# A change to a kernel

A Trainium2 kernel in raw Bass. Each change is traced through the code before it is run; then its result is given, and at the end why.

## The inputs

From the reference program:

~~~python
kernel_name = 'mk_lm_tower_d1_tok_ids256_r4_1cde92'
~~~

The reference program's inputs, by name, type and shape:

~~~text
x: int32 [64, 128]
L0_tok_freq_bands: float32 [32]
L0_tok_w1: float32 [64, 128]
L0_tok_b1: float32 [128]
L0_tok_gamma: float32 [128]
L0_tok_beta: float32 [128]
L0_tok_w2: float32 [128, 64]
L0_tok_b2: float32 [64]
L0_attn_in_proj_w: float32 [644, 64]
L0_attn_conv_w: float32 [384, 1, 4]
L0_attn_conv_b: float32 [384]
L0_attn_dt_bias: float32 [4]
L0_attn_A_log: float32 [4]
L0_attn_D: float32 [4]
L0_attn_norm_w: float32 [256]
L0_attn_out_proj_w: float32 [64, 256]
L0_ffn_Wg: float32 [8, 64]
L0_ffn_bg: float32 [8]
L0_ffn_W1: float32 [8, 256, 64]
L0_ffn_b1: float32 [8, 256]
L0_ffn_W2: float32 [8, 64, 256]
L0_ffn_b2: float32 [8, 64]
~~~

## The kernel

This version passes the check below. Parts that the changes do not touch are left out, as marked.

~~~python
from contextlib import ExitStack
import numpy as np
import concourse.bass as bass
from concourse import mybir
F32 = mybir.dt.float32
F16 = mybir.dt.float16
I32 = mybir.dt.int32
U32 = mybir.dt.uint32
ALU = mybir.AluOpType
ACT = mybir.ActivationFunctionType
AX = mybir.AxisListType
NSEQ, T = 64, 128
D, HID = 64, 128
NF = 32
DI, NH, HD, NS, KW = 256, 4, 64, 64, 4
NXBC = DI + 2 * NS
NIN = DI + NXBC + NH
E, EH = 8, 256
GB = 4
NG = NSEQ // GB
GT = GB * T
NK = 3 * NF + 1
PAD = 3
SW = PAD + T + 1
NQ = 2 * E
LN_EPS = 1e-5
WSCALE = 256.0
MASKED = -1e30
NCH = 4
NP = E // 2
def constants():
# ... lines 32 to 36 left out
    dft[:, 0] = np.tile(cos, (1, 3))
    dft[:, 1] = np.tile(-sin, (1, 3))
# ... lines 39 to 45 left out
    return {
# ... lines 47 to 51 left out
        "iota": np.tile(np.arange(E, dtype=np.float32), (128, 1)),
    }
def build(nc, inp, out):
    with ExitStack() as ctx:
        def sb(name, shape, dt=F32):
            return ctx.enter_context(nc.sbuf_tensor(name, shape, dt))
        def sem(name):
            return ctx.enter_context(nc.semaphore(name))
        bank = [ctx.enter_context(nc.psum_tensor(f"bank{i}", [128, 512], F32)) for i in range(8)]
# ... lines 61 to 89 left out
        bg = sb("bg", [128, E])
        ew1_hi = sb("ew1_hi", [128, E * EH], F16)
        ew1_lo = sb("ew1_lo", [128, E * EH], F16)
        eb1 = sb("eb1", [128, NQ])
        ew2 = sb("ew2", [128, NQ, D])
# ... lines 95 to 106 left out
        coef = sb("coef", [NK, NSEQ])
        h = sb("h", [128, NG, GB, 2, D])
        ut_parts = sb("ut_parts", [128, NSEQ, SW], F16)
        ut_pair = sb("ut_pair", [128, NSEQ, SW], F16)
# ... lines 111 to 125 left out
        cs_dram = nc.dram_tensor("cs_dram", [NSEQ * NH, T], F32).ap()
        csb = sb("csb", [128, GB * NH, T])
        dec = sb("dec", [128, GB, NH, T])
# ... lines 129 to 156 left out
        share_dram = nc.dram_tensor("share_dram", [E, GT], F32).ap()
# ... lines 158 to 161 left out
        res = sb("res", [128, GB, D])
        ew1 = dec[:, :, :, :].rearrange("p b h t -> p (b h t)")
        csb_flat = csb[:, :, :].rearrange("p a t -> p (a t)")
        win = csb_flat[:, 0:NIN]
# ... lines 166 to 173 left out
        mixer_loaded = sem("mixer_loaded")
        bigloaded = sem("bigloaded")
        poolset = sem("poolset")
        utset = sem("utset")
# ... lines 178 to 181 left out
        mix_weights = sem("mix_weights")
        scaled = sem("scaled")
        expert_weights = sem("expert_weights")
        spec_ps = sem("spec_ps")
        m2_ready = sem("m2_ready")
# ... lines 187 to 289 left out
        big_loads = [
# ... lines 291 to 298 left out
            (bg[:, :], inp["bg"].partition_broadcast(128)),
            (ew1[0:D, :], inp["ew1T"]), (ew1[D:128, :], inp["ew1T"]),
            (eb1[:, :], inp["eb1"].rearrange("e (j p) -> p (e j)", j=2)),
            (ew2[:, :, :], inp["ew2T"].rearrange("(q p) d -> p q d", p=128)),
            (eb2[:, :], inp["eb2"].rearrange("(p e) d -> (e d) p", e=2)),
        ]
        NIDS, NTOKEN, NMIXER, NBIG = len(ids_loads), len(token_loads), len(mixer_loads), len(big_loads)
        DVE_TURNS = [1, 3, 5, 7, 9]
        def half(q):
            return 2 * (2 * (q // 4) + q % 2) + (q % 4) // 2
        def hid_done(q, f):
            on_act = [t for t in range(NQ) if t not in DVE_TURNS]
            done, turns = (hid_dve, DVE_TURNS) if q in DVE_TURNS else (hid_act, on_act)
            return done, len(turns) * f + (turns.index(q) + 1)
        def live(g):
            return not isinstance(g, int) or 0 <= g < NG
        def at(k, n):
            return isinstance(k, int) and k == n
        def after(g, n):
            return not isinstance(g, int) or g >= n
        def stretch(eng, step, lead, unroll, end, steps, extra={}):
            def written_out(k):
                step(k, k % unroll)
                if k in extra:
                    extra[k]()
            for k in range(lead):
                written_out(k)
            with eng.Fori(0, (end - lead) // unroll) as i:
                for s in range(unroll):
                    step(i * unroll + (lead + s), (lead + s) % unroll)
            for k in range(end, steps):
                written_out(k)
        def half_cols(a):
            return slice(a * NSEQ * NH // 2, (a + 1) * NSEQ * NH // 2)
        def down_bank(k, p):
            return bank[p if p >= 2 and at(k, NG + 1) else 6 + p % 2]
        T_LEAD, T_END, T_STEPS = 6, 12, NG + 5
        L_LEAD, L_STEPS = 4, NG + 3
        @block.sync
        def _(sp_):
            for dst, src in ids_loads:
                sp_.dma_start(dst, src, allow_slow_non_contiguous=True).then_inc(ids_loaded, 16)
            for dst, src in token_loads:
                sp_.dma_start(dst, src, allow_slow_non_contiguous=True).then_inc(token_loaded, 16)
            for dst, src in mixer_loads:
                sp_.dma_start(dst, src, allow_slow_non_contiguous=True).then_inc(mixer_loaded, 16)
            sp_.wait_ge(bias_zeroed, 1)
            sp_.dma_start(bias_row[D - 1:D, :], inp["convb"].rearrange("(a c) -> a c", a=1)) \
               .then_inc(bias_loaded, 16)
            def save_sums(a):
                sp_.wait_ge(csT_ready, a + 1)
                sp_.dma_start(cs_dram[a * 128:(a + 1) * 128, :], csT[:, a, :]).then_inc(cs_saved, 16)
                sp_.wait_ge(cs_saved, 16 * (a + 1))
            save_sums(0)
            def step(k, slot):
                m, f, r = k, k - 2, k - 4
                if at(k, 3):
                    save_sums(1)
                if live(m):
                    if after(m, 1):
                        sp_.wait_ge(exponent_ready, m * GB)
                    sp_.dma_start(csb[:, :, :], cs_dram[bass.ts(m, GB * NH), :].partition_broadcast(128)) \
                       .then_inc(csb_loaded, 16)
                if live(r):
                    sp_.wait_ge(res_ready, r + 1)
                    sp_.dma_start(out[bass.ts(r, GB)].rearrange("b t d -> t b d"), res[:, :, :]) \
                       .then_inc(stored, 16)
                if live(f):
                    sp_.wait_ge(combT_ready, f + 1)
                    if after(f, 1):
                        sp_.wait_ge(share_loaded, 32 * f)
                    sp_.dma_start(share_dram, combT[:, :]).then_inc(share_saved, 16)
                    if after(f, 1):
                        sp_.wait_ge(prod_ready, NP * f)
                    sp_.wait_ge(share_saved, 16 * f + 16)
                    for e in range(2):
                        sp_.dma_start(share[e * D:(e + 1) * D, :, :],
                                      share_dram.rearrange("(p e) t -> e p t", e=2)[e].partition_broadcast(D)) \
                           .then_inc(share_loaded, 16)
            stretch(sp_, step, L_LEAD, 1, NG, L_STEPS + 1)
            sp_.wait_ge(stored, 16 * NG)
        @block.gpsimd
        def _(pool):
            pool.memset(mhalf_w[:, :], -0.5).then_inc(poolc, 1)
            pool.memset(coef[:, :], 1.0).then_inc(poolset, 1)
            pool.memset(mhalf[:, :], -0.5).then_inc(poolc, 1)
            pool.memset(wz_lo[:, :], 0.0).then_inc(poolset, 1)
            pool.memset(bias_row[:, :], 0.0).then_inc(bias_zeroed, 1)
            pool.memset(ut_parts[:, :, 0:PAD], 0.0).then_inc(utset, 1)
            pool.memset(ut_pair[:, :, 0:PAD + 1], 0.0).then_inc(utset, 1)
            pool.memset(udup[:, :, :, :, D - 1:D], 1.0).then_inc(const_rows, 1)
            pool.wait_ge(m2_ready, 1)
            pool.wait_ge(poolc, 2)
            def inverse(c):
                cols = bass.ts(c, NSEQ // NCH)
                pool.tensor_tensor(inv[:, cols], m2[:, cols], mhalf_w[:, cols], ALU.pow).then_inc(inv_ready, 1)
            inverse(0)
            def step(k, slot):
                w, f, c = k, k - 1, k - 3
                ws, fs, cs_ = slot, (slot - 1) % 2, (slot - 1) % 2
                if live(w):
                    if isinstance(w, int):
                        pool.wait_ge(coef_ready, w // (NG // NCH) + 1)
                    if after(w, 2):
                        pool.wait_ge(h_ps, w - 1)
                    pool.tensor_tensor(wsc[:, ws], w1c[:, None, :].to_broadcast([NK, GB, HID]),
                                       coef[:, bass.ts(w, GB), None].to_broadcast([NK, GB, HID]),
                                       ALU.mult).then_inc(wsc_ready, 1)
                if isinstance(k, int) and k < NCH - 1:
                    inverse(k + 1)
                if live(c):
                    pool.wait_ge(h1_ready, c + 1)
                    if after(c, 2):
                        pool.wait_ge(ssq2_ready, c - 1)
                    pool.tensor_tensor(csq[:, cs_], h[:, c, :, 1, :], h[:, c, :, 1, :], ALU.mult) \
                        .then_inc(csq_ready, 1)
                if live(f):
                    pool.wait_ge(var1_ready, f + 1)
                    if after(f, 2):
                        pool.wait_ge(hn_ready, f - 1)
                    pool.tensor_tensor(rstd1[:, fs], var1[:, fs], mhalf[:, :], ALU.pow).then_inc(rstd1_ready, 1)
                if live(c):
                    pool.wait_ge(var2_ready, c + 1)
                    if after(c, 2):
                        pool.wait_ge(u_ready, c - 1)
                    pool.tensor_tensor(rstd2[:, cs_], var2[:, cs_], mhalf[:, :], ALU.pow).then_inc(rstd2_ready, 1)
                if at(k, 3):
                    pool.wait_ge(bigloaded, 16 * NBIG)
                    pool.tensor_tensor(dskip_eye[:, :, :], ident[:, None, :].to_broadcast([128, NH, T]),
                                       dskip[:, :, None].to_broadcast([128, NH, T]), ALU.mult).then_inc(skip_ready, 1)
                    pool.memset(ones[:, :], 1.0).then_inc(poolset, 1)
                    pool.memset(euler[:, :], float(np.e)).then_inc(poolc, 1)
                    pool.wait_ge(scaled, 2)
                    pool.tensor_tensor(ew1_lo[:, :], ew1[:, :], ew1_hi[:, :], ALU.subtract) \
                        .then_inc(expert_weights, 1)
            stretch(pool, step, T_LEAD, 2, T_END, T_STEPS)
            def lstep(k, slot):
                m, o, f, r = k, k - 1, k - 2, k - 3
                def skip(b):
                    if live(m):
                        pool.wait_ge(mix_ready, GB * m + (b + 1))
                        pool.tensor_tensor(dec[:, b], dec[:, b], dskip_eye[:, :, :], ALU.add).then_inc(skip_ready, 1)
                def add_pair(p):
                    if live(f) and not at(k, NG + 1):
                        pool.wait_ge(prod_ready, NP * f + (p + 1))
                        if p > 1:
                            pool.wait_ge(acc_sum, (NP - 1) * f + (p - 1))
                        pool.tensor_tensor(prod[:, 0, :], prod[:, 0, :], prod[:, p, :], ALU.add) \
                            .then_inc(acc_sum, 1)
                if live(r) and not at(k, L_STEPS - 1):
                    pool.wait_ge(prod_ready, NP * r + NP)
                    pool.wait_ge(acc_sum, (NP - 1) * r + (NP - 2))
                    if after(r, 1):
                        pool.wait_ge(out_ps, r)
                    pool.tensor_tensor(acc[:, :], prod[:, 0, :], prod[:, NP - 1, :], ALU.add).then_inc(acc_sum, 1)
                if live(f):
                    pool.wait_ge(gap_ready, f + 1)
                    pool.tensor_tensor(egap[:, :], euler[:, :], gap[:, :], ALU.pow).then_inc(egap_ready, 1)
                if live(o):
                    pool.wait_ge(ysq_ready, o + 1)
                    if after(o, 1):
                        pool.wait_ge(yssq_ps, o)
                    pool.tensor_tensor(ysum[:, :], ysq[:, 0, :], ysq[:, 1, :], ALU.add).then_inc(ysum_ready, 1)
                if live(o):
                    pool.wait_ge(yvar_ready, o + 1)
                    pool.tensor_tensor(yrstd[:, :], yvar[:, :], mhalf[:, :], ALU.pow).then_inc(yrstd_ready, 1)
                skip(0)
                skip(1)
                skip(2)
                if live(o):
                    pool.wait_ge(h2_ready, o + 1)
                    pool.tensor_tensor(hsq2[:, :, :], h[:, o, :, 1, :], h[:, o, :, 1, :], ALU.mult) \
                        .then_inc(hsq2_ready, 1)
                skip(3)
                if live(o):
                    pool.wait_ge(var3_ready, o + 1)
                    pool.tensor_tensor(rstd3[:, :], var3[:, :], mhalf[:, :], ALU.pow).then_inc(rstd3_ready, 1)
                add_pair(1)
                add_pair(2)
            stretch(pool, lstep, L_LEAD, 1, NG, L_STEPS)
        @block.scalar
        def _(act):
            for dst, src in big_loads:
                act.dma_start(dst, src, allow_slow_non_contiguous=True).then_inc(bigloaded, 16)
            act.wait_ge(token_loaded, 16 * NTOKEN)
            def step(k, slot):
                f, b, d = k - 1, k - 2, k - 4
                fs, bs = (slot - 1) % 2, slot
                if live(f):
                    act.wait_ge(h_ps, f + 1)
                    if after(f, 2):
                        act.wait_ge(var1_ready, f - 1)
                    for j in range(GB):
                        ins = act.activation(hsq[:, fs, j, :], bank[fs][:, j * T:(j + 1) * T], ACT.Square,
                                             accum_out=ssq1[:, fs, j:j + 1])
                    ins.then_inc(ssq1_ready, 1)
                if live(b):
                    act.wait_ge(hnT_ps, b + 1)
                    if after(b, 2):
                        act.wait_ge(h1_ps, b - 1)
                    act.activation(gel[:, bs, :], bank[2 + bs][:, :], ACT.Gelu, bias=beta[:, :],
                                   scale=gamma[:, :]).then_inc(gel_ready, 1)
                if live(d):
                    act.wait_ge(uT_ps, d + 1)
                    act.wait_ge(utset, 2)
                    uT = bank[5][:, :].rearrange("p (b t) -> p b t", b=GB)
                    act.activation(ut_pair[D:128, bass.ts(d, GB), PAD + 1:PAD + T + 1], uT[D:128], ACT.Copy) \
                       .then_inc(uhi_ready, 1)
                    act.activation(ut_parts[0:D, bass.ts(d, GB), PAD:PAD + T], uT[0:D], ACT.Copy) \
                       .then_inc(uhi_ready, 1)
                if live(d):
                    act.wait_ge(uhi_ready, 2 * d + 2)
                    act.activation(ut_pair[0:D, bass.ts(d, GB), PAD:PAD + T],
                                   ut_parts[0:D, bass.ts(d, GB), PAD:PAD + T], ACT.Copy).then_inc(pair_ready, 1)
                if at(k, 2):
                    act.wait_ge(bigloaded, 16 * NBIG)
                    act.activation(ew1[:, :], ew1[:, :], ACT.Copy, scale=WSCALE).then_inc(scaled, 1)
                    act.wait_ge(scaled, 1)
                    act.activation(ew1_hi[:, :], ew1[:, :], ACT.Copy).then_inc(scaled, 1)
            def soft_exp(a):
                if a == 0:
                    act.activation(aneg[:, :], aneg[:, :], ACT.Exp).then_inc(aexp, 1)
                act.wait_ge(sp_dve, 3 * a + 1)
                act.activation(sp[1][:, half_cols(a)], sp[1][:, half_cols(a)], ACT.Exp).then_inc(sp_act, 1)
            def soft_ln(a):
                act.wait_ge(sp_dve, 3 * a + 2)
                act.activation(sp[0][:, half_cols(a)], sp[2][:, half_cols(a)], ACT.Ln).then_inc(sp_act, 1)
            stretch(act, step, T_LEAD, 2, T_END, T_STEPS, {13: lambda: soft_exp(0), 14: lambda: soft_ln(0)})
            def lstep(k, slot):
                m, o, f = k, k - 1, k - 2
                def relu(q):
                    if live(f):
                        act.wait_ge(hid_ps, NQ * f + (q + 1))
                        if q >= 4 or after(f, 1):
                            act.wait_ge(down_done, NQ * f + (q - 3))
                        act.activation(hid[:, q % 4, :], bank[4 + q % 2][:, :], ACT.Relu,
                                       bias=eb1[:, half(q):half(q) + 1]) \
                           .then_inc(hid_act, 1)
                def silu_x(i):
                    if i == 0 and after(m, 2):
                        act.wait_ge(y_ps, 2 * m - 2)
                    act.wait_ge(x_ps, 2 * m + (i + 1))
                    act.activation(xs[:, slot, 2 * i:2 * i + 2].rearrange("p b h d -> p (b h d)"), bank[2 * i][:, :],
                                   ACT.Silu, scale=1.0 / WSCALE).then_inc(xs_ready, 1)
                def silu_z(i):
                    act.wait_ge(z_ps, 2 * m + (i + 1))
                    if i == 0 and after(m, 1):
                        act.wait_ge(yg_ready, 2 * m)
                    act.activation(zs[:, i, :], bank[3 - i][:, :], ACT.Silu, scale=1.0 / WSCALE) \
                       .then_inc(zs_ready, 1)
                def decay(b):
                    if live(m):
                        act.wait_ge(exponent_ready, GB * m + (b + 1))
                        act.activation(dec[:, b], dec[:, b], ACT.Exp).then_inc(decay_ready, 1)
                if live(m):
                    silu_x(0)
                if live(m):
                    silu_z(0)
                    silu_x(1)
                if live(o):
                    act.wait_ge(yg_ready, 2 * o + 2)
                    if after(o, 1):
                        act.wait_ge(ysum_ready, o)
                    act.activation(ysq[:, :, :], yg[:, :, :], ACT.Square).then_inc(ysq_ready, 1)
                relu(0)
                if live(m):
                    act.wait_ge(bc_ps, m + 1)
                    if after(m, 1):
                        act.wait_ge(g_ps, m)
                    act.activation(bT[:, :], bank[0][0:NS, :], ACT.Silu,
                                   scale=1.0 / WSCALE).then_inc(bc_ready, 1)
                    act.activation(cT[:, :], bank[0][NS:128, :], ACT.Silu,
                                   scale=1.0 / WSCALE).then_inc(bc_ready, 1)
                relu(2)
                if live(f):
                    act.wait_ge(combT_ps, f + 1)
                    if after(f, 1):
                        act.wait_ge(share_saved, 16 * f)
                    act.activation(combT[:, :], bank[1][0:E, :], ACT.Copy).then_inc(combT_ready, 1)
                relu(4)
                if live(m):
                    silu_z(1)
                relu(6)
                for b in range(GB):
                    decay(b)
                if at(k, 0):
                    soft_exp(1)
                    soft_ln(1)
                relu(8)
                relu(10)
                relu(11)
                relu(12)
                relu(13)
                relu(14)
                relu(15)
            stretch(act, lstep, L_LEAD, 2, NG, L_STEPS)
        @block.vector
        def _(dve):
            count = [0]
            def link(ins):
                count[0] += 1
                ins.then_inc(dvec, 1)
                dve.wait_ge(dvec, count[0])
            dve.wait_ge(ids_loaded, 16 * NIDS)
            dve.tensor_copy(idsf[:, :], ids[:, :]).then_inc(ids_ready, 1)
            link(dve.tensor_reduce(rowsum[0:NK, 0:1], w1x[:, :], AX.X, ALU.add))
# ... lines 605 to 616 left out
            def coefficients(c):
                cols = bass.ts(c, NSEQ // NCH)
                dve.wait_ge(inv_ready, c + 1)
                link(dve.tensor_tensor(im2[0:NF, cols], m2[0:NF, cols], zero[0:NF, cols], ALU.subtract))
                link(dve.scalar_tensor_tensor(coef[0:NF, cols], im2[0:NF, cols], freq[:, :], inv[0:NF, cols],
                                              ALU.mult, ALU.mult))
                link(dve.tensor_tensor(coef[NF:2 * NF, cols], im[NF:2 * NF, cols], inv[NF:2 * NF, cols], ALU.mult))
                link(dve.tensor_tensor(re[2 * NF:, cols], re[2 * NF:, cols], inv[2 * NF:, cols], ALU.mult))
                dve.tensor_tensor(coef[2 * NF:3 * NF, cols], re[2 * NF:, cols], zero[2 * NF:, cols], ALU.add) \
                   .then_inc(coef_ready, 1)
# ... lines 627 to 634 left out
            def input_weights():
                dve.wait_ge(mixer_loaded, 16 * NMIXER)
                link(dve.tensor_tensor(win[:, :], win[:, :], wlast[:, :], ALU.subtract))
                link(dve.tensor_scalar(win[:, :], win[:, :], WSCALE, None, ALU.mult))
                dve.wait_ge(poolset, 2)
                for d0, s0, n in ((0, 0, DI), (DI, DI + NXBC, NH)):
                    link(dve.tensor_copy(wz_hi[:, d0:d0 + n], win[:, s0:s0 + n]))
                    link(dve.tensor_tensor(wz_lo[0:D, d0:d0 + n], win[0:D, s0:s0 + n], wz_hi[0:D, d0:d0 + n],
                                           ALU.subtract))
                dve.sem_inc(dt_weights, 1)
            def conv_weights(j):
                tap = taps[:, KW - 1 - j, :]
                link(dve.tensor_tensor(tap, win[:, DI:DI + NXBC], tap, ALU.mult))
                if j == 0:
                    dve.wait_ge(bias_loaded, 16)
                    link(dve.scalar_tensor_tensor(tap, bias_row[:, :], WSCALE, tap, ALU.mult, ALU.add))
                link(dve.tensor_copy(wc_hi[:, j, :], tap))
                rows = slice(0, D) if j % 2 == 0 else slice(D, 128)
                link(dve.tensor_tensor(wc_lo[rows, j // 2, :], tap[rows], wc_hi[rows, j, :], ALU.subtract))
                dve.sem_inc(mix_weights, 1)
            def late_weights():
                dve.wait_ge(bigloaded, 16 * NBIG)
                for a in range(2):
                    link(dve.tensor_scalar(wo[:, a, 0, :], wo[:, a, 0, :], normw[:, a:a + 1], None, ALU.mult))
                    link(dve.tensor_reduce(rowsum[:, 0:1], wo[:, a, 0, :], AX.X, ALU.add))
                    link(dve.tensor_scalar(rowsum[:, 1:2], rowsum[:, 0:1], -1.0 / D, None, ALU.mult))
                    link(dve.tensor_scalar(wo[:, a, 1, :], wo[:, a, 0, :], rowsum[:, 1:2], None, ALU.add))
                link(dve.tensor_scalar(wg[:, :], wg[:, :], WSCALE, None, ALU.mult))
                link(dve.tensor_copy(wg_hi[:, :], wg[:, :]))
                link(dve.tensor_tensor(wg_lo[:, :], wg[:, :], wg_hi[:, :], ALU.subtract))
                link(dve.tensor_scalar(eb1[:, :], eb1[:, :], WSCALE, None, ALU.mult))
                link(dve.tensor_scalar(ew2[:, :, :], ew2[:, :, :], 1.0 / WSCALE, None, ALU.mult))
                dve.sem_inc(expert_weights, 1)
            def step(k, slot):
                f, b, c, d, e = k - 1, k - 2, k - 3, k - 4, k - 5
                fs, bs, cs_, ds_ = (slot - 1) % 2, slot, (slot - 1) % 2, slot
                if live(b):
                    dve.wait_ge(rstd1_ready, b + 1)
                    if after(b, 2):
                        dve.wait_ge(hnT_ps, b - 1)
                    dve.tensor_tensor(hn[:, bs], bank[bs][:, :].rearrange("p (b c) -> p b c", b=GB),
                                      rstd1[:, bs, :, None].to_broadcast([128, GB, HID]),
                                      ALU.mult).then_inc(hn_ready, 1)
                if live(c):
                    dve.wait_ge(h1_ps, c + 1)
                    dve.tensor_tensor(h[:, c], bank[4][:, :].rearrange("p (b i d) -> p b i d", b=GB, i=2),
                                      b2x[:, None, :, :].to_broadcast([128, GB, 2, D]), ALU.add) \
                       .then_inc(h1_ready, 1)
                if live(d):
                    dve.wait_ge(rstd2_ready, d + 1)
                    if after(d, 2):
                        dve.wait_ge(uT_ps, d - 1)
                    dve.tensor_tensor(udup[:, ds_, :, :, 0:D - 1],
                                      h[:, d, :, 1, None, 0:D - 1].to_broadcast([128, GB, 2, D - 1]),
                                      rstd2[:, ds_, :, None, None].to_broadcast([128, GB, 2, D - 1]),
                                      ALU.mult).then_inc(u_ready, 1)
                if live(f):
                    dve.wait_ge(ssq1_ready, f + 1)
                    dve.tensor_scalar(var1[:, fs], ssq1[:, fs], 1.0 / HID, LN_EPS, ALU.mult, ALU.add) \
                       .then_inc(var1_ready, 1)
                if live(c):
                    dve.wait_ge(csq_ready, c + 1)
                    dve.tensor_reduce(ssq2[:, cs_], csq[:, cs_], AX.X, ALU.add).then_inc(ssq2_ready, 1)
                    dve.wait_ge(ssq2_ready, c + 1)
                    dve.tensor_scalar(var2[:, cs_], ssq2[:, cs_], 1.0 / D, LN_EPS, ALU.mult, ALU.add) \
                       .then_inc(var2_ready, 1)
                if live(e):
                    dve.wait_ge(dt_ps, e + 1)
                    dve.tensor_scalar(dt[:, bass.ts(e, GB * NH)], bank[6][:, 0:GB * NH], 1.0 / WSCALE, None,
                                      ALU.mult).then_inc(dt_copied, 1)
                if live(d):
                    uT = bank[5][:, :].rearrange("p (b t) -> p b t", b=GB)
                    dve.wait_ge(uhi_ready, 2 * d + 1)
                    dve.tensor_tensor(ut_parts[D:128, bass.ts(d, GB), PAD:PAD + T], uT[D:128],
                                      ut_pair[D:128, bass.ts(d, GB), PAD + 1:PAD + T + 1], ALU.subtract) \
                       .then_inc(ulo_ready, 1)
                if isinstance(k, int) and k < NCH - 1:
                    coefficients(k + 1)
                if at(k, 1):
                    input_weights()
                if isinstance(k, int) and 2 <= k < 2 + KW:
                    conv_weights(k - 2)
            def soft_start(a):
                dve.wait_ge(dt_copied, NG // 2 * (a + 1))
                v = dt[:, half_cols(a)].rearrange("p (b h) -> p b h", h=NH)
                link(dve.tensor_tensor(v, v, dtbias[:, None, :].to_broadcast([128, NSEQ // 2, NH]), ALU.add))
                dve.scalar_tensor_tensor(sp[1][:, half_cols(a)], dt[:, half_cols(a)], -1.0, dt[:, half_cols(a)],
                                         ALU.mult, ALU.min).then_inc(sp_dve, 1)
            def soft_middle(a):
                dve.wait_ge(sp_act, 2 * a + 1)
                dve.tensor_scalar(sp[2][:, half_cols(a)], sp[1][:, half_cols(a)], 1.0, None, ALU.add) \
                   .then_inc(sp_dve, 1)
                if a == 0:
                    dve.wait_ge(aexp, 1)
                    link(dve.tensor_scalar(aneg[:, :], aneg[:, :], -1.0, None, ALU.mult))
            def soft_end(a):
                dve.wait_ge(sp_act, 2 * a + 2)
                lnw, e_, w = (t[:, half_cols(a)] for t in sp)
                one = csT[:, a, :]
                link(dve.tensor_scalar(one, w, 1.0, None, ALU.is_equal))
                link(dve.tensor_tensor(lnw, lnw, one, ALU.add))
                link(dve.tensor_tensor(lnw, lnw, e_, ALU.mult))
                link(dve.scalar_tensor_tensor(w, w, -1.0, one, ALU.add, ALU.add))
                link(dve.reciprocal(e_, w))
            def soft_last(a):
                lnw, e_, w = (t[:, half_cols(a)] for t in sp)
                link(dve.tensor_tensor(lnw, lnw, e_, ALU.mult))
                link(dve.scalar_tensor_tensor(dt[:, half_cols(a)], dt[:, half_cols(a)], 0.0, lnw, ALU.max, ALU.add))
                link(dve.tensor_tensor(e_.rearrange("p (b h) -> p b h", h=NH),
                                       dt[:, half_cols(a)].rearrange("p (b h) -> p b h", h=NH),
                                       aneg[:, None, :].to_broadcast([128, NSEQ // 2, NH]), ALU.mult))
                dve.sem_inc(sp_dve, 1)
            def take_sums(a):
                dve.wait_ge(cs_ps, a + 1)
                dve.tensor_copy(cs[:, half_cols(a)], bank[7][:, 0:128]).then_inc(cs_ready, 1)
            def take_transposed(a):
                dve.wait_ge(csT_ps, a + 1)
                dve.tensor_copy(csT[:, a, :], bank[7][:, 128:256]).then_inc(csT_ready, 1)
            stretch(dve, step, T_LEAD, 2, T_END, T_STEPS,
                    {12: lambda: soft_start(0), 14: lambda: soft_middle(0), 15: lambda: soft_end(0),
                     16: lambda: soft_last(0), 17: lambda: take_sums(0), 18: lambda: take_transposed(0)})
            soft_start(1)
            late_weights()
            def lstep(k, slot):
                m, o, f, r = k, k - 1, k - 2, k - 3
                def relu(q):
                    if live(f):
                        dve.wait_ge(hid_ps, NQ * f + (q + 1))
                        if q >= 4 or after(f, 1):
                            dve.wait_ge(down_done, NQ * f + (q - 3))
                        dve.tensor_scalar(hid[:, q % 4, :], bank[4 + q % 2][:, :], eb1[:, half(q):half(q) + 1], 0.0,
                                          ALU.add, ALU.max).then_inc(hid_dve, 1)
                def weigh(p, f):
                    if live(f):
                        dve.wait_ge(down_done, NQ * f + (4 * p + 4))
                        if p == 0 and after(f, 1):
                            dve.wait_ge(acc_sum, (NP - 1) * f)
                        dve.wait_ge(share_loaded, 32 * f + 32)
                        dve.scalar_tensor_tensor(prod[:, p, :], down_bank(f + 2, p)[:, :], eb2[:, p:p + 1],
                                                 share[:, p, :], ALU.add, ALU.mult).then_inc(prod_ready, 1)
                def exponents(b):
                    if live(m):
                        if b == 0:
                            dve.wait_ge(csb_loaded, 16 * m + 16)
                            if after(m, 1):
                                dve.wait_ge(y_ps, 2 * m)
                        for i in range(NH):
                            col = (b * NH + i)
                            ins = dve.scalar_tensor_tensor(dec[:, b, i, :], csb[:, col, :],
                                                           cs[:, bass.ds(m * (GB * NH) + col, 1)], mask[:, :],
                                                           ALU.subtract, ALU.min)
                        ins.then_inc(exponent_ready, 1)
                def mix(b):
                    if live(m):
                        if b == 0:
                            dve.wait_ge(g_ps, m + 1)
                        dve.wait_ge(decay_ready, GB * m + (b + 1))
                        for i in range(NH):
                            ins = dve.scalar_tensor_tensor(dec[:, b, i, :], dec[:, b, i, :],
                                                           dt[:, bass.ds(m * (GB * NH) + (b * NH + i), 1)],
                                                           bank[1][:, b * T:(b + 1) * T], ALU.mult, ALU.mult)
                        ins.then_inc(mix_ready, 1)
                def gate_y(i):
                    if live(m):
                        dve.wait_ge(y_ps, 2 * m + (i + 1))
                        dve.wait_ge(zs_ready, 2 * m + 2)
                        if i == 0 and after(m, 1):
                            dve.wait_ge(o_ps, m)
                        dve.tensor_tensor(yg[:, i, :], bank[2 + i][:, :], zs[:, i, :], ALU.mult) \
                           .then_inc(yg_ready, 1)
                if live(f):
                    dve.wait_ge(u2T_ps, f + 1)
                    if after(f, 1):
                        dve.wait_ge(hid_ps, NQ * f)
                    dve.tensor_copy(u2T[:, :], bank[1][:, :]).then_inc(u2hi_ready, 1)
                    dve.wait_ge(u2hi_ready, f + 1)
                    dve.tensor_tensor(u2T[D:128, :], bank[1][D:128, :], u2T[D:128, :], ALU.subtract) \
                       .then_inc(u2lo_ready, 1)
                weigh(3, r)
                if live(f):
                    dve.wait_ge(s_ps, f + 1)
                    dve.scalar_tensor_tensor(score[:, :, :], bank[1][:, 0:GB * E].rearrange("p (b e) -> p b e", b=GB),
                                             1.0 / WSCALE, bg[:, None, :].to_broadcast([128, GB, E]),
                                             ALU.mult, ALU.add).then_inc(gate, 1)
                    dve.wait_ge(gate, 7 * f + 1)
                exponents(0)
                if live(f):
                    for b in range(GB):
                        ins = dve.max(top[:, b, :], score[:, b, :])
                    ins.then_inc(gate, 1)
                    dve.wait_ge(gate, 7 * f + 2)
                    if after(f, 1):
                        dve.wait_ge(egap_ready, f)
                    dve.tensor_tensor(gap[:, :], top[:, :, 1], top[:, :, 0], ALU.subtract).then_inc(gap_ready, 1)
                    for b in range(GB):
                        ins = dve.max_index(topi[:, b, :], top[:, b, :], score[:, b, :])
                    ins.then_inc(gate, 1)
                relu(1)
                if live(f):
                    dve.wait_ge(gate, 7 * f + 3)
                    dve.tensor_copy(topf[:, :, :], topi[:, :, 0:2]).then_inc(gate, 1)
                    dve.wait_ge(egap_ready, f + 1)
                    dve.tensor_scalar(gsum[:, :], egap[:, :], 1.0, None, ALU.add).then_inc(gate_sum, 1)
                    dve.wait_ge(gate_sum, 2 * f + 1)
                    dve.reciprocal(prob[:, 0, :], gsum[:, :]).then_inc(gate_sum, 1)
                    dve.wait_ge(gate_sum, 2 * f + 2)
                    dve.tensor_tensor(prob[:, 1, :], egap[:, :], prob[:, 0, :], ALU.mult).then_inc(gate, 1)
                    dve.wait_ge(gate, 7 * f + 4)
                    for i in range(2):
                        ins = dve.tensor_tensor(pick[:, i], iota[:, None, :].to_broadcast([128, GB, E]),
                                                topf[:, :, i, None].to_broadcast([128, GB, E]), ALU.is_equal)
                    ins.then_inc(gate, 1)
                    dve.wait_ge(gate, 7 * f + 6)
                    ins = dve.tensor_tensor(pick[:, :], pick[:, :],
                                            prob[:, :, :, None].to_broadcast([128, 2, GB, E]), ALU.mult)
                    ins.then_inc(gate_mul, 1)
                    dve.wait_ge(gate_mul, f + 1)
                    if after(f, 1):
                        dve.wait_ge(combT_ps, f)
                    dve.tensor_tensor(comb[:, :, :], pick[:, 0], pick[:, 1], ALU.add).then_inc(gate, 1)
                if at(k, 2):
                    take_sums(1)
                relu(3)
                if at(k, 2):
                    take_transposed(1)
                relu(5)
                exponents(1)
                relu(7)
                exponents(2)
                exponents(3)
                if at(k, 1):
                    soft_end(1)
                    soft_last(1)
# ... lines 868 to 884 left out
                mix(3)
                if at(k, 0):
                    soft_middle(1)
                weigh(1, f)
# ... lines 889 to 909 left out
                gate_y(1)
            stretch(dve, lstep, L_LEAD, 1, NG, L_STEPS)
        @block.tensor
        def _(pe):
# ... lines 914 to 919 left out
            def step(k, slot):
# ... lines 921 to 929 left out
                if live(c):
                    if at(c, 0):
                        pe.wait_ge(tok_weights, 1)
                    pe.wait_ge(gel_ready, c + 1)
# ... lines 934 to 946 left out
                if live(e):
                    if at(e, 0):
                        pe.wait_ge(dt_weights, 1)
                    pe.wait_ge(ulo_ready, e + 1)
# ... lines 951 to 958 left out
                if live(d):
                    if at(d, 0):
                        pe.wait_ge(const_rows, 1)
                    pe.wait_ge(u_ready, d + 1)
# ... lines 963 to 969 left out
            def running_sums(a):
                pe.wait_ge(sp_dve, 3 * a + 3)
                if a == 1:
                    pe.wait_ge(csT_ready, 1)
                pe.matmul(bank[7][:, 0:128], upto[:, :], sp[1][:, half_cols(a)], start=True, stop=True) \
                  .then_inc(cs_ps, 1)
            def turn_sums(a):
                pe.wait_ge(cs_ready, a + 1)
                pe.transpose(bank[7][:, 128:256], cs[:, half_cols(a)], ident[:, :]).then_inc(csT_ps, 1)
            stretch(pe, step, T_LEAD, 2, T_END, T_STEPS, {17: lambda: running_sums(0), 18: lambda: turn_sums(0)})
            pe.wait_ge(mix_weights, KW)
            pe.wait_ge(pair_ready, NG)
            conv_parts = [(ut_parts, PAD - j, wc_hi[:, j, :]) for j in range(KW)] + \
                         [(ut_pair, PAD - 2 * j, wc_lo[:, j, :]) for j in range(KW // 2)]
            def lstep(k, slot):
# ... lines 985 to 1000 left out
                def project_z(i):
                    if i == 0 and live(o):
                        pe.wait_ge(yg_ready, 2 * o + 2)
                    if i == 1:
                        pe.wait_ge(xs_ready, 2 * m + 2)
                    for n, w_ in enumerate((wz_hi, wz_lo)):
                        ins = pe.matmul(bank[3 - i][:, :], w_[:, i * 128:(i + 1) * 128],
                                        ut_parts[:, bass.ts(m, GB), PAD:PAD + T], start=(n == 0), stop=(n == 1))
                    ins.then_inc(z_ps, 1)
                def project_bc():
                    pe.wait_ge(xs_ready, 2 * m + 1)
                    for n, (u, c0, w_) in enumerate(conv_parts):
                        ins = pe.matmul(bank[0][:, :], w_[:, DI:NXBC], u[:, bass.ts(m, GB), c0:c0 + T],
                                        start=(n == 0), stop=(n == len(conv_parts) - 1))
                    ins.then_inc(bc_ps, 1)
                def up(q):
                    if q == 0:
                        pe.wait_ge(u2lo_ready, f + 1)
                    if q >= 2:
                        pe.wait_ge(*hid_done(q - 2, f))
                    elif after(f, 1):
                        pe.wait_ge(*hid_done(NQ + q - 2, f - 1))
                    for n, w_ in enumerate((ew1_hi, ew1_lo)):
                        ins = pe.matmul(bank[4 + q % 2][:, :], w_[:, half(q) * 128:(half(q) + 1) * 128], u2T[:, :],
                                        start=(n == 0), stop=(n == 1))
                    ins.then_inc(hid_ps, 1)
                def down(q):
                    p, e, j = q // 4, q % 2, (q % 4) // 2
                    pe.wait_ge(*hid_done(q, f))
                    if q % 4 == 0 and p >= 2 and at(k, NG + 1):
                        pe.wait_ge(yvar_ready, NG)
                    elif q % 4 == 0 and (p >= 2 or after(f, 1)):
                        pe.wait_ge(prod_ready, NP * f + (p - 1))
                    if q == 4 and at(k, 2):
                        pe.wait_ge(csT_ready, 2)
                    pe.matmul(down_bank(k, p)[e * D:(e + 1) * D, :], ew2[:, half(q), :], hid[:, q % 4, :],
                              start=(j == 0), stop=(j == 1)).then_inc(down_done, 1)
# ... lines 1038 to 1048 left out
                if live(f):
                    if at(k, 2):
                        pe.wait_ge(expert_weights, 2)
                    pe.wait_ge(u2lo_ready, f + 1)
                    for j in range(GB):
# ... lines 1054 to 1059 left out
                for n in range(NQ // 2):
                    if live(f):
                        up(2 * n)
                        up(2 * n + 1)
                        if n:
                            down(2 * n - 2)
                            down(2 * n - 1)
                    if n == 0 and at(k, 2):
                        running_sums(1)
                    if n == 0 and live(m):
                        project_bc()
                    if n == 1 and at(k, 2):
                        turn_sums(1)
                    if n == 1 and live(f):
# ... lines 1074 to 1109 left out
                    if n == 6 and live(r):
                        if at(k, L_STEPS - 1):
                            parts = [prod[:, p, :] for p in range(NP)]
                            pe.wait_ge(prod_ready, NP * NG)
                        else:
                            parts = [acc[:, :]]
# ... lines 1116 to 1128 left out
                if live(m):
# ... lines 1130 to 1132 left out
                    for i in range(2):
# ... lines 1134 to 1140 left out
                        ins.then_inc(y_ps, 1)
            stretch(pe, lstep, L_LEAD, 2, NG, L_STEPS)
CONSTS = constants()
def kernel(**a):
    from concourse import bacc
    from concourse.bass_utils import run_bass_kernel_spmd
    def lay(x):
        return np.ascontiguousarray(np.asarray(x))
# ... lines 1149 to 1165 left out
    inp = {n: nc.dram_tensor(f"in_{n}", list(x.shape), mybir.dt.from_np(x.dtype), kind="ExternalInput").ap()
           for n, x in arrays.items()}
    out = nc.dram_tensor("out_tower", [NSEQ, T, D], F32, kind="ExternalOutput").ap()
# ... lines 1169 to 1172 left out
~~~

## The check

Each version is built for the chip and then run in the instruction-level simulator with its race detector on. The run must end, and the outputs must be finite and agree with the reference within bounds. A version can fail by a data race, a semaphore race, a deadlock, NaN or inf, wrong values, a read of memory that it has not written, or a refusal by the build. The simulator fills memory that was never written with NaN and refuses most reads of bytes that still belong to an earlier tile.

## Change 1, to the kernel above

~~~diff
--- before.py
+++ after.py
@@ -422,16 +422,16 @@
                     if after(c, 2):
                         pool.wait_ge(u_ready, c - 1)
                     pool.tensor_tensor(rstd2[:, cs_], var2[:, cs_], mhalf[:, :], ALU.pow).then_inc(rstd2_ready, 1)
-                if at(k, 3):
+                if at(k, NG):
                     pool.wait_ge(bigloaded, 16 * NBIG)
                     pool.tensor_tensor(dskip_eye[:, :, :], ident[:, None, :].to_broadcast([128, NH, T]),
                                        dskip[:, :, None].to_broadcast([128, NH, T]), ALU.mult).then_inc(skip_ready, 1)
                     pool.memset(ones[:, :], 1.0).then_inc(poolset, 1)
                     pool.memset(euler[:, :], float(np.e)).then_inc(poolc, 1)
-                    pool.wait_ge(scaled, 2)
-                    pool.tensor_tensor(ew1_lo[:, :], ew1[:, :], ew1_hi[:, :], ALU.subtract) \
-                        .then_inc(expert_weights, 1)
             stretch(pool, step, T_LEAD, 2, T_END, T_STEPS)
+            pool.wait_ge(scaled, 2)
+            pool.tensor_tensor(ew1_lo[:, :], ew1[:, :], ew1_hi[:, :], ALU.subtract) \
+                .then_inc(expert_weights, 1)
             def lstep(k, slot):
                 m, o, f, r = k, k - 1, k - 2, k - 3
                 def skip(b):
@@ -510,13 +510,15 @@
                     act.wait_ge(uhi_ready, 2 * d + 2)
                     act.activation(ut_pair[0:D, bass.ts(d, GB), PAD:PAD + T],
                                    ut_parts[0:D, bass.ts(d, GB), PAD:PAD + T], ACT.Copy).then_inc(pair_ready, 1)
-                if at(k, 2):
+                if at(k, NG + 1):
                     act.wait_ge(bigloaded, 16 * NBIG)
                     act.activation(ew1[:, :], ew1[:, :], ACT.Copy, scale=WSCALE).then_inc(scaled, 1)
+                if at(k, NG + 2):
                     act.wait_ge(scaled, 1)
                     act.activation(ew1_hi[:, :], ew1[:, :], ACT.Copy).then_inc(scaled, 1)
             def soft_exp(a):
                 if a == 0:
+                    act.wait_ge(bigloaded, 16 * NBIG)
                     act.activation(aneg[:, :], aneg[:, :], ACT.Exp).then_inc(aexp, 1)
                 act.wait_ge(sp_dve, 3 * a + 1)
                 act.activation(sp[1][:, half_cols(a)], sp[1][:, half_cols(a)], ACT.Exp).then_inc(sp_act, 1)
@@ -716,6 +718,8 @@
                     conv_weights(k - 2)
             def soft_start(a):
                 dve.wait_ge(dt_copied, NG // 2 * (a + 1))
+                if a == 0:
+                    dve.wait_ge(bigloaded, 16 * NBIG)
                 v = dt[:, half_cols(a)].rearrange("p (b h) -> p b h", h=NH)
                 link(dve.tensor_tensor(v, v, dtbias[:, None, :].to_broadcast([128, NSEQ // 2, NH]), ALU.add))
                 dve.scalar_tensor_tensor(sp[1][:, half_cols(a)], dt[:, half_cols(a)], -1.0, dt[:, half_cols(a)],
@@ -776,6 +780,8 @@
                     if live(m):
                         if b == 0:
                             dve.wait_ge(csb_loaded, 16 * m + 16)
+                            if at(k, 0):
+                                dve.wait_ge(expert_weights, 1)
                             if after(m, 1):
                                 dve.wait_ge(y_ps, 2 * m)
                         for i in range(NH):
~~~

### Trace

1. The diff, hunk by hunk.
- Pool, `step`: the block with `dskip_eye`, `ones` and `euler` moves from trip 3 to trip NG. The `ew1_lo` subtract, with its `scaled` wait and `expert_weights` increment, moves to after `stretch`.
- Scalar, `step`: the scaling of `ew1` moves from trip 2 to trip NG + 1, and the `ew1_hi` copy to trip NG + 2.
- Scalar, `soft_exp(0)`: gains a `bigloaded` wait before `aneg`.
- Vector, `soft_start(0)`: gains a `bigloaded` wait before `dtbias`.
- Vector, `exponents(0)` at k = 0: gains `dve.wait_ge(expert_weights, 1)`.

2. Constants. NG = 64 // 4 = 16, T_STEPS = 21, T_LEAD = 6, T_END = 12. `stretch` writes out trips 0 to 5, loops over 6 to 11, and writes out 12 to 20. So `at(k, 16)`, `at(k, 17)` and `at(k, 18)` each meet an integer k once. None of the moved blocks is lost.

3. Pool block at trip 16. Its trip-16 neighbours are f = 15 and c = 13. The block waits only for `bigloaded`, which the scalar queue's DMAs raise without waiting for Pool.
Do counts elsewhere shift? `poolset` is waited at 2 in `input_weights`, and its first two increments are the memsets of `coef` and `wz_lo`, issued at the head of Pool's stream. Pool itself waits for `poolc` at 2, met by the memsets of `mhalf_w` and `mhalf`. The third increments remain third. `skip_ready` still begins with `dskip_eye`, since `skip(b)` runs only in `lstep`. `euler` is read by Pool in `lstep`, with `gap_ready` waited in between. The PE lines that read `ones` are left out; the order of increments on `skip_ready`, `poolset` and `poolc` is unchanged.

4. Scalar block. Trip 17 scales `ew1` in place after `bigloaded`; trip 18 waits `scaled` 1 and writes `ew1_hi`, raising it to 2. Could this deadlock with Pool? Pool waits `scaled` 2 after all its trips. Scalar's trips up to 18 need `h_ps`, `hnT_ps` and `uT_ps`, which depend on Pool products `rstd1` and `rstd2` from trips up to 18. Pool's last such product is c = 15 at k = 18, before the wait. No cycle arises.

5. Removed waits. `aneg` and `dtbias` were covered earlier by the trip-2 `bigloaded` wait on Scalar and what followed it. `soft_exp(0)` runs after trip 13, now before trip 17, and has its own wait. `soft_start(0)` runs after trip 12 and also has one. The Vector multiply of `aneg` waits `aexp` 1. `soft_start(1)` follows on the same engine. Those holes are closed.

6. The storage of `ew1`. `ew1 = dec[:, :, :, :].rearrange("p b h t -> p (b h t)")`: 4 * 4 * 128 = 2048 elements, equal to E * EH = 2048. It covers all of `dec`. So `exponents(0)` of Vector's `lstep` trip 0, writing `dec[:, 0, i, :]`, destroys `ew1` columns 0 to 511. Every read of `ew1` must finish first. The last one is Pool's `pool.tensor_tensor(ew1_lo[:, :], ew1[:, :], ew1_hi[:, :], ALU.subtract)`.

7. Scalar's uses of `ew1` against that write. Trip 18 of Scalar precedes its trip 19, where d = 15 raises `uhi_ready` to 31 and then 32. Vector waits `uhi_ready` 2 * 15 + 1 = 31 at its own trip 19. The Trainium skill page on PSUM states that the ScalarE queue is strict FIFO, and Pool's `scaled` wait covers the copy as well. That pair holds together.

8. Pool's use against that write. In the passing code the subtract sat at trip 3, before Pool's `rstd2_ready` increments for later groups that Vector waits on. Now it follows Pool's trip 20, so every `rstd1_ready`, `rstd2_ready` and `csq_ready` increment precedes it. Only the new wait can order it.

9. Who increments `expert_weights`? Pool once, on the subtract. Vector once, at the end of `late_weights()`: `dve.sem_inc(expert_weights, 1)`. PE waits for 2 at k = 2, the sum of both, which is unambiguous.
Vector's own stream is `soft_start(1)`, `late_weights()`, then `stretch(dve, lstep, ...)`. So Vector's increment is issued before Vector reaches `dve.wait_ge(expert_weights, 1)`. From 0 the semaphore reaches 1 by that increment alone. The wait at 1 is met by Vector itself, whether Pool has finished or not.

10. Does any other wait in front of the write help? `csb_loaded` 16 comes from Sync's first `csb` DMA, which follows `save_sums(0)` and `csT_ready` 1. That chain runs through Vector trip 18, PE and Scalar, with no Pool instruction after trip 20. `if after(m, 1)` is false at m = 0, so `y_ps` is not waited. `gate` and `egap_ready` need live f, which is false at k = 0. In `late_weights`, `bigloaded` comes from DMA. Nothing orders the subtract before the write.

11. Likely timing. Pool starts the subtract soon after Scalar's trip 18. Vector still has trips 19 and 20, `soft_start(1)` and about fifteen linked operations. The Trainium skill page on GPSIMD measures 4497 ns for a two-input add at 2048 elements, so Pool may well be done by then and the values may come out right. The ordering defect does not depend on that: the two increments come from two engines, unordered with one another, and Pool's may come before or after the wait.

12. Remaining places. `ew1_lo` and `ew1_hi` are read by PE at k = 2 after `expert_weights` 2, so their contents are written first. No new operand is introduced; Pool touches only SBUF.

13. Weighing. The single open fault is the threshold 1 on a semaphore raised by both Vector and Pool. It shows first as a wait that different increments can meet, before the write to `dec`; the unordered read and write of `dec` is its consequence and the runner-up. Deadlock, a refused build and NaN have no support in the printed lines. The forecast is a semaphore race, with a data race next.

Verdict before the run: it fails with a semaphore race (chance of passing: 6 in 100).

### Result

The version failed with a data race.

~~~text
RaceCondition: Single-core race (core 0)
WRITE(dec) without proper synchronization with prior op READ(dec) which is Pool instruction #85, but this WRITE is only synchronized with Pool instructions through #84.
Prior Instruction I-371 :  PL TensorTensor wait:S[scaled]>=2 out=[dt.float16@ew1_lo_set:[[2048, 128], [1, 2048]]] in=[dt.float32@dec_set:[[2048, 128], [1, 2048]], dt.float16@ew1_hi_set:[[2048, 128], [1, 2048]]] op=AluOpType.subtract  update:S[expert_weights]++1
Current Instruction I-1817 : DVE TensorScalarPtr wait:S[expert_weights]>=1 out=[dt.float32@dec_set:[[2048, 128], [1, 128]]] in=[dt.float32@csb_set:[[2048, 128], [1, 128]], dt.float32@cs_set:[[256, 128], [1, 1]], dt.float32@mask_set:[[128, 128], [1, 128]]] op0=AluOpType.subtract reverse0=False op1=AluOpType.min reverse1=False apply_transpose=False is_tensor_scalar_addr=False is_scalar_tensor_tensor=True is_tensor_tensor_scan=False negate_second_output=False 
~~~

## Trying a fix

Steps 9 and 10 found it. DVE I-1817 writes `dec` under `expert_weights` >= 1, which Vector's own `sem_inc` meets, while Pool #85 (I-371) reads `ew1` there. The wait must count both increments, hence 2; PE's printed wait already does.

~~~diff
--- before.py
+++ after.py
@@ -782,5 +782,5 @@
                             dve.wait_ge(csb_loaded, 16 * m + 16)
                             if at(k, 0):
-                                dve.wait_ge(expert_weights, 1)
+                                dve.wait_ge(expert_weights, 2)
                             if after(m, 1):
                                 dve.wait_ge(y_ps, 2 * m)
~~~

Vector has raised `expert_weights` once in `late_weights()`, so 2 needs Pool's completed subtract before `dec` is written. Pool's subtract needs `scaled` 2 from Scalar trip 18 and nothing of Vector's `lstep`, so no cycle forms. No third increment is printed. The remaining risk is a second race that the first report hid, likely only in left-out PE lines reading `ones`, whose memset moved to trip 16; that weighs little. Chance of passing: 90 in 100.

The patched version passed the check.

The run confirms that waiting for both increments clears the reported race, and no second race showed, so the worry about left-out PE lines that read `ones` did not come true; the patched version was not run on a chip. The patch cures the fault. It forbids the overlap of Pool's subtract with Vector's first exponents, which was the race itself, and keeps every part of the change but the threshold of the added wait. The change's other hunks were not tested alone.

## Why change 1 failed

A wait for a count orders an engine's work by itself only if the count cannot be reached without an increment that follows that work. This follows from the increments in the code: one of the two is Vector's own, and 2 needs both. Before the change the subtract stood at trip 3, ahead of later `rstd2_ready` increments that Vector waits for.

On a chip the engines synchronize only through semaphores, as the Trainium skill's architecture page says, so late Pool work would read exponents in place of weights and spoil `ew1_lo`. Whether the timing would ever allow it is not run; the order is not guaranteed.

The trace in hindsight. Steps 6 to 10 reached the pair, the wait and the self-supplied increment. Step 13 misranked the outcome: it expected "a wait that different increments can meet" to be reported first and put the `dec` race second, while the checker reported the two accesses to `dec`.

Pool's increment is ordered neither after the wait for 1 nor after Vector's increment, but Vector's own increment, issued ahead of that wait, meets it either way. The forecast erred in expecting a semaphore race from the low threshold. The patched version's wait counts both increments, so it removes the data race.

Step 8 gave the passing code's protection correctly: the order from the subtract at trip 3 through the later `rstd2_ready` increments.

Step 5's claims hold: `soft_exp(0)` and `soft_start(0)` have their own `bigloaded` waits.

To carry over. When a wait is added to guard reuse of a buffer, count every increment of that semaphore, the waiting engine's own earlier ones included, and set the threshold so that it cannot be met without the one being waited for. A threshold that can be met without the other engine leaves a data race on the buffer, unless something else orders the two accesses.
